# A change to a kernel

A Trainium2 kernel in raw Bass. Each change is traced through the code before it is run; then its result is given, and at the end why.

## The inputs

From the reference program:

~~~python
kernel_name = 'mk_gnn_ffn_d1_gnn_r32_4f9da9'
~~~

The reference program's inputs, by name, type and shape:

~~~text
x: float32 [3125, 256]
src: int32 [53125]
dst: int32 [53125]
L0_gnn_W_self: float32 [256, 256]
L0_gnn_W_neigh: float32 [256, 256]
L0_gnn_b: float32 [256]
L0_ffn_gate_w: float32 [256, 16]
L0_ffn_gate_b: float32 [16]
L0_ffn_w1: float32 [16, 256, 512]
L0_ffn_b1: float32 [16, 512]
L0_ffn_w2: float32 [16, 512, 256]
L0_ffn_b2: float32 [16, 256]
L0_ffn_gamma: float32 [256]
L0_ffn_beta: float32 [256]
~~~

## The kernel

This version passes the check below. Parts that the changes do not touch are left out, as marked.

~~~python
import concourse.bass as bass
from concourse import mybir
from contextlib import ExitStack
N = 3125
D = 256
E = 53125
NEXP = 16
F = 512
EPS = 1e-5
P = 128
KC = D // P
FC = F // P
BT = 125
NB = N // BT
NG = 5
EW = E // BT
GD = 5
NGRP = N // GD
NSEG = 5
BG = BT // GD
QT = 4
NQ = NSEG * P // QT
# ... lines 23 to 29 stand in the diff
UNMATCHED = NSEG * P * P - E
DIV = 4195.0
DIV_BITS = 19
HS = 2 * D + 2
AGGW = N + P
WSS = 16.0
WS1 = 16.0
WS2 = 64.0
NITEM = NEXP + (2 * N - NEXP) // P
SKIP = 1 << 20
ARENA = 8176
# ... lines 41 to 46 stand in the diff
STATS_BEFORE = {2: 2, 9: 3, 15: 4}
WINDOWS_BEFORE = 8
TURN_WINDOWS_BEFORE = 12
TAIL = [2, 4, 6, 6, 4, 3]
TAIL_AT = [sum(TAIL[:q]) for q in range(len(TAIL) + 1)]
NT = len(TAIL)
PIECES = [(b, min(b + 2, TAIL_AT[q + 1])) for q in range(NT) for b in range(TAIL_AT[q], TAIL_AT[q + 1], 2)]
GK = NEXP + 1
PSPLIT = 112
def build(nc, x, src, dst, w_self, w_neigh, gnn_b, gate_w, gate_b, w1, b1, w2, b2, gamma, beta, out):
# ... lines 57 to 61 left out
    with ctx:
        def sb(name, shape, dt=f32):
            return ctx.enter_context(nc.sbuf_tensor(name, shape, dt))
        def sem(name):
            return ctx.enter_context(nc.semaphore(name))
# ... lines 67 to 71 left out
        W1 = sb("W1", [P, NEXP, 2, KC, F], f16)
        W2 = sb("W2", [P, NEXP, 2, FC, D], f16)
        AGG = sb("AGG", [P, KC + 1, AGGW])
# ... lines 75 to 81 left out
        mhalf = sb("mhalf", [P, 8])
# ... lines 83 to 87 left out
        gw = sb("gw", [P, KC, NEXP])
        gb_b = sb("gb_b", [BT, NEXP])
        beta_b = sb("beta_b", [BT, D])
# ... lines 91 to 103 left out
        rstds = sb("rstds", [BT, NB])
# ... lines 105 to 107 left out
        def part(words):
            a = at[0]
            at[0] += words
            assert at[0] <= ARENA, at[0]
            return arena[:, a:a + words]
        w1_f = W1[:, :, :, :, :].rearrange("p e s c f -> p (e s c f)").bitcast(f32)
        w2_f = W2[:, :, :, :, :].rearrange("p e s c f -> p (e s c f)").bitcast(f32)
        agg_f = AGG[:, :, :].rearrange("p k c -> p (k c)")
        LASTW = (NEXP - 1) * KC * F
        X = w2_f[0:BT, 0:NB * D].rearrange("p (b d) -> p b d", d=D)
        H = w2_f[0:BT, NB * D:2 * NB * D].rearrange("p (b d) -> p b d", d=D)
        assert 2 * NB * D <= LASTW
        pro = [0]
        def scratch(words):
            a = pro[0]
            pro[0] += words
            assert pro[0] <= LASTW, pro[0]
# ... lines 125 to 137 left out
        below = [scratch((EW + 1) // 2).bitcast(f16)[:, 0:EW] for _ in range(NSEG)]
# ... lines 139 to 150 left out
        wsnf = scratch(KC * 2 * D).rearrange("p (k d) -> p k d", k=KC)
        wsn = scratch(2 * KC * 2 * D // 2).bitcast(f16).rearrange("p (a k d) -> p a k d", a=2, k=KC)
        brow_f = scratch(2 * D)[0:33, :]
        brow = scratch(D)[0:33, :].bitcast(f16)
        bias_one = scratch(64)[0:33, :].bitcast(f16)[:, 0:BT]
        b1rows = scratch(P)[0:NEXP * FC, :]
        hT = [scratch(2 * KC * P // 2).bitcast(f16).rearrange("p (a k t) -> p a k t", a=2, k=KC) for _ in range(4)]
        stats0 = scratch(NB * 6)[0:BT, :].rearrange("p (b s) -> p b s", s=6)
        mv0 = scratch(NB * 2)[0:BT, :].rearrange("p (b s) -> p b s", s=2)
        rstd0, nmr0, *tmp0 = [scratch(NB)[0:BT, :] for _ in range(4)]
        iota_f = scratch(P)
        lower_f = scratch(BT)[0:BT, :]
        fb_node = scratch(FBT)[0:BT, :].bitcast(i32)
        fb_acc = scratch(D + 1)[0:BT, :]
        fb_deg = scratch(2)[0:BT, :]
        fb_f = w2_f[0:BT, NB * D:NB * D + FBT * (D + P // 2)]
        fb_msg = [fb_f[:, u * D:(u + 1) * D].bitcast(f16) for u in range(FBT)]
        fb_sel = [fb_f[:, FBT * D + u * P // 2:FBT * D + (u + 1) * P // 2].bitcast(f16) for u in range(FBT)]
        assert FBT * (D + P // 2) <= NB * D
        AT = [agg_f[:, v * NB * P // 2:(v + 1) * NB * P // 2].bitcast(f16).rearrange("p (h d) -> p h d", d=P) for v in range(2)]
        assert NB * P <= AGGW
        own = agg_f[0:BT, AGGW:AGGW + NB * D].rearrange("p (b d) -> p b d", d=D)
        row_tok = agg_f[0:BT, AGGW:AGGW + NB * D].bitcast(f16).rearrange("p (b v k c) -> p b v k c", v=2, k=2, c=P)[:, :, 0, :, :]
        row_blk = agg_f[0:BT, AGGW:AGGW + NB * D].bitcast(f16).rearrange("p (b v k c) -> p b v k c", v=2, k=2, c=P)[:, :, 1, :, :]
        HW = part(NB * HS // 2).bitcast(f16).rearrange("p (b w) -> p b w", w=HS)
        edges = part(NQ * QT).bitcast(f16).rearrange("p (q h u) -> p q h u", h=2, u=QT)
        xx = part(2 * D).rearrange("p (a d) -> p a d", d=D)
# ... lines 178 to 186 stand in the diff
        rowi2 = part(2)[0:BT, :].bitcast(i32)
        block1 = part(NB)[0:BT, :]
# ... lines 189 to 206 stand in the diff
        at_e = part(BK * NEXP)[0:BT, :].rearrange("p (b k e) -> p b k e", k=2, e=NEXP)
        eq = part(BK * NITEM // 2)[0:BT, :].bitcast(f16).rearrange("p (j i) -> p j i", i=NITEM)
        itemf = part(BK)[0:BT, :]
        tile_of = part(BK)[0:BT, :].bitcast(i32)
        cnt, ntile, pincl, tile0, upto, scr = [part(NEXP) for _ in range(6)]
        cnti = part(NEXP).bitcast(i32)
        slot_id = part(NITEM)
# ... lines 214 to 218 left out
        xT = part(2 * 2 * KC * P // 2).bitcast(f16).rearrange("p (s a k t) -> p s a k t", s=2, a=2, k=KC)
# ... lines 220 to 222 left out
        hl = part(2 * F // 2).bitcast(f16).rearrange("p (s t) -> p s t", t=F)
        yo = part(4 * D).rearrange("p (s d) -> p s d", d=D)
        WPLACE = 2 * KC * F + 4 * FC * D
        agg_w = agg_f[:, AFTER_GT:AFTER_GT + WPLACE].bitcast(f16)
        w1e = agg_w[:, 0:4 * KC * F].rearrange("p (s a k f) -> p s a k f", s=2, a=2, k=KC)
        w2e = agg_w[:, 4 * KC * F:2 * WPLACE].rearrange("p (s a c d) -> p s a c d", s=4, a=2, c=FC)
        at[0] = 0
        part(4 * D + 4 * P + 2 * FC + 2 * F + 2 * F + 4 * D)
        wstg3 = arena[:, at[0]:at[0] + KC * F]
        wstg4 = agg_f[:, 0:KC * F]
# ... lines 233 to 239 left out
        assert AFTER_GT + WPLACE + D <= (KC + 1) * AGGW
# ... lines 241 to 244 left out
        Z = w2_f[:, 0:NB * 2 * D].rearrange("p (b k d) -> p b k d", k=2, d=D)
# ... lines 246 to 254 left out
        mv3 = [part(TM * 2)[0:BT, :].rearrange("p (b s) -> p b s", s=2) for _ in range(2)]
        rstd3 = [part(TM)[0:BT, :] for _ in range(2)]
        tmp3 = [part(TM)[0:BT, :] for _ in range(2)]
        last_tmp = part(2 * TM)[0:BT, :]
        def xb(lo, hi):
            if hi <= TAIL_AT[2]:
                return XB_EARLY[0:BT, lo:hi, :]
            if hi <= TAIL_AT[4]:
                return XB_MID[0:BT, lo - TAIL_AT[2]:hi - TAIL_AT[2], :]
            return XB_LATE[0:BT, lo - TAIL_AT[4]:hi - TAIL_AT[4], :]
        PS = ctx.enter_context(nc.psum_tensor("PS", [P, 8, 512], f32))
# ... lines 266 to 269 left out
        p_hT = [PS[:, v, 0:KC * P].rearrange("p (k t) -> p k t", t=P)[:, :, 0:BT] for v in range(2)]
        p_hw = [PS[0:BT, 2 + v, :] for v in range(4)]
# ... lines 272 to 276 left out
        p_xT = PS[:, 6, 0:KC * P].rearrange("p (k t) -> p k t", t=P)
# ... lines 278 to 280 left out
        p_xT2 = PS[:, 0, 0:KC * P].rearrange("p (k t) -> p k t", t=P)
# ... lines 282 to 286 left out
        p_x16 = [PS[:, s, 0:256].bitcast(f16).rearrange("p (a k t) -> p a k t", a=2, k=KC) for s in range(2)]
# ... lines 288 to 309 left out
        x_loaded = [sem(f"x_loaded{c}") for c in range(NPRO)]
        x_stats = sem("x_stats")
        rsqrt_steps = sem("rsqrt_steps")
# ... lines 313 to 317 left out
        hw_summed = sem("hw_summed")
# ... lines 319 to 324 left out
        fb_gathered = [sem(f"fb_gathered{u}") for u in range(FBT)]
# ... lines 326 to 329 left out
        fb_moved = sem("fb_moved")
        bounds_made = sem("bounds_made")
        dve_step = sem("dve_step")
        waits_passed = sem("waits_passed")
        loop_open = sem("loop_open")
        oh_ready = sem("oh_ready")
# ... lines 336 to 348 stand in the diff
        xt_lo = sem("xt_lo")
        xx_stored = sem("xx_stored")
        xh_stored = sem("xh_stored")
        xtT_made = sem("xtT_made")
        xtT_copied = sem("xtT_copied")
        logits = sem("logits")
# ... lines 355 to 412 left out
        DMA = 16
        def carry(engine):
            engine.sem_inc(waits_passed, 1)
        def counted_link(engine, signal, base):
            n = [0]
            def link(ins, alone=False):
                n[0] += 1
                ins.then_inc(signal, 1)
                engine.wait_ge(signal, base + n[0])
                if alone:
                    carry(engine)
            return link, n
        def rsqrt(v, link, var, tmp, y, eps=None):
            if eps is None:
                link(v.tensor_scalar(tmp[0], var, EPS, None, ALU.add))
            else:
                link(v.tensor_tensor(tmp[0], var, eps, ALU.add))
            link(v.tensor_scalar(tmp[1].bitcast(i32), tmp[0].bitcast(i32), 1, None, ALU.logical_shift_right))
            link(v.tensor_scalar(y.bitcast(i32), tmp[1].bitcast(i32), -1.0, float(0x5F3759DF), ALU.mult, ALU.add))
            for c in range(3):
                link(v.scalar_tensor_tensor(tmp[1], y, -0.5, y, ALU.mult, ALU.mult))
                link(v.tensor_tensor(tmp[1], tmp[1], tmp[0], ALU.mult))
                link(v.scalar_tensor_tensor(y, tmp[1], 1.5, y, ALU.add, ALU.mult))
        def rsqrt_column(v, link, var, vs, t, y):
            link(v.scalar_tensor_tensor(vs, quads[0:BT, :], var, quads_eps[0:BT, :], ALU.mult, ALU.add))
            link(v.tensor_scalar(t.bitcast(i32), vs[:, 0:1].bitcast(i32), 1, None, ALU.logical_shift_right))
            link(v.tensor_scalar(y.bitcast(i32), t.bitcast(i32), -1.0, float(0x5F3759DF) - 2.0 ** 31, ALU.mult, ALU.add))
            for c in range(3):
                link(v.scalar_tensor_tensor(t, y, vs[:, c:c + 1], y, ALU.mult, ALU.mult))
                link(v.scalar_tensor_tensor(y, t, 3.0, y, ALU.subtract, ALU.mult))
        def run_item(job, n, ahead, m):
            k = n + ahead
            if m is not None:
# ... lines 446 to 448 left out
        def is_last(j):
            return isinstance(j, int) and j == NB - 1
        def is_late(j):
            return isinstance(j, int) and j >= NB - 2
        def in_end(j):
            return isinstance(j, int) and j >= NB - 3
        def xx_of(j):
            return xx2 if is_last(j) else xx
# ... lines 457 to 464 stand in the diff
                bs = slice(PRO_AT[c], PRO_AT[c + 1])
                for ps in HALVES:
                    sp.dma_start(X[ps, bs, :], x_b[ps, bs, :]).then_inc(x_loaded[c], DMA)
            for t, e in ((gw[:, :, :], gate_w.rearrange("(k p) e -> p k e", p=P)),
                         (gb_b[:, :], gate_b.rearrange("(a d) -> a d", a=1).to_broadcast([BT, NEXP])),
                         (beta_b[:, :], beta.rearrange("(a d) -> a d", a=1).to_broadcast([BT, D])),
                         (b1rows, b1.rearrange("e (c f) -> (e c) f", f=P))):
                sp.dma_start(t, e).then_inc(const_loaded, DMA)
            sp.sem_inc(xx_stored, DMA)
            sp.sem_inc(xh_stored, DMA)
            def xx_store(j):
                sp.wait_ge(x1_ready, j + 1)
                sp.dma_start(out[j * BT:(j + 1) * BT, :], xx_of(j)[0:BT, 0, :]).then_inc(xx_stored, DMA)
            def xh_store(j):
# ... lines 479 to 498 stand in the diff
            xx_store(NB - 1)
            xh_store(NB - 1)
            def xb_load(q):
                bs = slice(TAIL_AT[q], TAIL_AT[q + 1])
                for ps in HALVES:
                    sp.dma_start(xb(bs.start, bs.stop)[ps], out_b[ps, bs, :]).then_inc(xb_loaded[q], DMA)
            sp.wait_ge(last_lo, 2)
            sp.wait_ge(x16_made, 4)
            xb_load(0)
            xb_load(1)
            sp.wait_ge(b2_zeroed, 1)
            for g0 in (0, 32, 64):
                sp.dma_start(b2f[g0:g0 + NEXP, :], b2).then_inc(tail_loaded, DMA)
                sp.dma_start(b2f[g0 + NEXP:g0 + GK, :], beta.rearrange("(a d) -> a d", a=1)).then_inc(tail_loaded, DMA)
            sp.dma_start(gamma_b, gamma.rearrange("(a d) -> a d", a=1).to_broadcast([BT, D])).then_inc(tail_loaded, DMA)
            sp.wait_ge(gates_made, 1)
            xb_load(2)
            xb_load(3)
            sp.wait_ge(w2_copied, NITEM)
            for q in range(4, NT):
                xb_load(q)
            for s in range(4):
                sp.wait_ge(yo_out[s], NITEM // 4 * DMA)
            for q in range(NT):
                bs = slice(TAIL_AT[q], TAIL_AT[q + 1])
                for ps in HALVES:
                    sp.dma_start(Z[ps, bs, :, :], z_b[ps, bs, :, :]).then_inc(z_loaded[q], DMA)
            bs = slice(TAIL_AT[NT - 1], NB)
            sp.wait_ge(out_ready, 1)
            for ps in HALVES:
                sp.dma_start(out_b[ps, bs, :], Y[ps, bs, :]).then_inc(last_stored, DMA)
            sp.wait_ge(last_stored, 2 * DMA)
            sp.wait_ge(out_stored, (NT - 1) * 2 * DMA)
        @block.gpsimd
        def _(pool):
# ... lines 534 to 543 left out
            g.memset(bias_one, 1.0).then_inc(consts_made, 1)
            g.memset(mhalf[:, :], -0.5).then_inc(consts_made, 1)
# ... lines 546 to 557 left out
            def node_scales(c):
                bs = slice(PRO_AT[c], PRO_AT[c + 1])
                y, t0, t1 = rstd0[:, bs], tmp0[0][:, bs], tmp0[1][:, bs]
                link, _ = counted_link(pool, rsqrt_steps, 7 * c)
                pool.wait_ge(x_moments, c + 1)
                link(g.tensor_scalar(t0, mv0[:, bs, 1], EPS, None, ALU.add))
                link(g.tensor_tensor(y, t0, mhalf[0:BT, 0:PRO[c]], ALU.pow))
                link(g.tensor_tensor(t1, y, y, ALU.mult))
                link(g.tensor_tensor(t1, t1, t0, ALU.mult))
                link(g.tensor_scalar(t1, t1, -0.5, 1.5, ALU.mult, ALU.add))
                link(g.tensor_tensor(y, y, t1, ALU.mult))
                link(g.tensor_tensor(t1, mv0[:, bs, 0], y, ALU.mult))
                g.tensor_scalar(nmr0[:, bs], t1, -1.0, None, ALU.mult).then_inc(x_stats, 1)
            node_scales(0)
            pool.wait_ge(starts_made, 1)
            for s in range(NSEG):
# ... lines 574 to 580 stand in the diff
            g.memset(HW[:, :, 2 * D:HS], 1.0).then_inc(cleared, 1)
            pool.wait_ge(flag_ready, 1)
            flag = pool.value_load(irregular[0:1, 0:1], min_val=0, max_val=1)
            with pool.If(flag == 1):
                pool.wait_ge(hw_lo, NB)
                pool.wait_ge(h_turned, NB)
                g.dma_start(hw_b, HW[0:BT, :, 0:2 * D]).then_inc(fb_table, DMA)
                g.dma_start(srow, src.rearrange("(p c) -> p c", c=EW)).then_inc(fb_rows, DMA)
                pool.wait_ge(fb_table, DMA)
                with pool.Fori(0, NB) as w:
                    with pool.Fori(0, FB_ROUNDS) as r:
                        pool.wait_ge(fb_staged, FB_ROUNDS * w + r + 1)
                        carry(pool)
                        for u in range(FBT):
                            g.indirect_dma_start(fb_msg[u], None, hw_tab[:, :],
                                                 bass.IndirectOffsetOnAxis(ap=fb_node[:, u:u + 1], axis=0)
                                                 ).then_inc(fb_gathered[u], DMA)
                pool.wait_ge(fb_ended, 1)
            def fetch(n):
                pool.wait_ge(x16_copied, n + 1)
                g.indirect_dma_start(xsr[:, n % 4, :].bitcast(f16), None, xh_tab[:, :],
                                     bass.IndirectOffsetOnAxis(ap=tok_of[:, n:n + 1], axis=0)).then_inc(xs_in[n % 4], DMA)
            def send(n):
# ... lines 604 to 611 stand in the diff
                g.tensor_tensor(xh[0:BT, 1, :], xt, xh[0:BT, 0, :], ALU.subtract).then_inc(xt_lo, 1)
            pool.wait_ge(tok_of_made, 1)
            pool.wait_ge(xx_stored, (NB + 1) * DMA)
            pool.wait_ge(xh_stored, (NB + 1) * DMA)
            for n in range(FETCH_AHEAD):
                fetch(n)
            g.memset(b2f, 0.0).then_inc(b2_zeroed, 1)
# ... lines 619 to 624 left out
            def row_scales(q):
                s, n = q % 2, TAIL[q]
                y, t0, t1 = rstd3[s][:, 0:n], tmp3[0][:, 0:n], tmp3[1][:, 0:n]
                link, _ = counted_link(pool, scale_steps, 5 * q)
# ... lines 629 to 632 left out
                link(g.tensor_tensor(y, t0, mhalf[0:BT, 0:n], ALU.pow))
# ... lines 634 to 649 left out
        def _(act):
# ... lines 651 to 662 left out
            a.activation(wsn[:, 0, :, :], wsnf, ACT.Copy, scale=WSS).then_inc(wsn_hi, 1)
            for k in range(NB + 3):
                b = k
                if b < NB:
                    if b in PRO_AT:
                        act.wait_ge(x_stats, PRO_AT.index(b) + 1)
                    a.activation(H[:, b, :], X[:, b, :], ACT.Identity, bias=nmr0[:, b:b + 1], scale=rstd0[:, b:b + 1]).then_inc(h_made, 1)
                b = k - 1
                if 0 <= b < NB:
                    act.wait_ge(h_turned, b + 1)
                    if b >= 4:
                        act.wait_ge(hw_summed, b - 3)
                    a.activation(hT[b % 4][:, 0, :, 0:BT], p_hT[b % 2], ACT.Copy).then_inc(hT_hi, 1)
                if b == TURN_WINDOWS_BEFORE + 1:
                    act.wait_ge(edges_turned, 1)
                    for h in range(2):
                        a.activation(edges[:, :, h, :], p_edges[h].rearrange("p (q u) -> p q u", u=QT), ACT.Copy).then_inc(edges_out, 1)
                    a.activation(b1T[:, :], p_b1, ACT.Copy).then_inc(b1_out, 1)
                b = k - 3
                if 0 <= b < NB:
                    act.wait_ge(hw_summed, b + 1)
                    a.activation(HW[0:BT, b, 0:D], p_hw[b % 4][:, D:2 * D], ACT.Copy).then_inc(hw_hi, 1)
            def A_evict(j, s):
                if j >= NB:
                    return
                n = min(QT, BG - QT * s)
                act.wait_ge(tiles_done, BG * j + QT * s + n)
                if j >= 2 and s == 0:
# ... lines 691 to 696 stand in the diff
                a.activation(xh[0:BT, 0, :], xx_of(j)[0:BT, 1, :], ACT.Copy).then_inc(xt_hi, 1)
            def xtT_out(j):
                act.wait_ge(xtT_made, j + 2)
                to, of = (xtT2, p_xT2) if is_last(j) else (xtT, p_xT)
                a.activation(to, of[:, :, 0:BT], ACT.Copy).then_inc(xtT_copied, 1)
# ... lines 702 to 729 stand in the diff
                act.wait_ge(last_loaded, 2 * DMA)
                a.activation(w[:, NEXP - 1, 0, :, :].rearrange("p k f -> p (k f)"), src_f, ACT.Copy, scale=scale).then_inc(last_hi, 1)
            act.wait_ge(delta, 1)
            a.activation(ratio[:, :], ratio[:, :], ACT.Exp).then_inc(ratio_made, 1)
            def x_out(s, m):
                n = 4 * m + s
                act.wait_ge(x16_made, n + 1)
                act.wait_ge(l1_done, n + 1)
                a.activation(xT[:, s % 2, :, :, :], p_x16[s % 2], ACT.Copy).then_inc(x16_copied, 1)
            def relu(s, m):
# ... lines 740 to 743 left out
                for c in range(FC):
                    ins = a.activation(hr[:, s % 2, c * P:(c + 1) * P], p_h[s % 2][:, c * P:(c + 1) * P], ACT.Relu,
                                       bias=b1e[:, s % 2, c:c + 1], scale=1.0 / WS1)
                ins.then_inc(relu_done, 1)
            def high(s, m):
# ... lines 749 to 751 left out
                a.activation(hh[:, s % 2, :], hr[:, s % 2, :], ACT.Copy).then_inc(hi_split, 1)
            def weigh(s, m):
# ... lines 754 to 757 left out
                a.activation(yo[:, s, :], p_y[s % 2], ACT.Copy).then_inc(yo_ready, 1)
# ... lines 759 to 766 left out
            for n in range(-3, NITEM):
                act_step(n)
                if n == 9:
                    act.wait_ge(gates_made, 1)
                    for c in (0, 64):
                        a.activation(G3[:, :, c:c + GK], gates, ACT.Copy).then_inc(g3_hi, 1)
            for lo in range(0, NB, 8):
                hi = min(lo + 8, NB)
                act.wait_ge(gT_made, lo // 8 + 1)
                a.activation(gT[:, lo:hi, 0:BT], p_gT[:, lo:hi, 0:BT], ACT.Copy).then_inc(gT_copied, 1)
            act.wait_ge(w1_copied, NITEM)
            for lo, hi in PIECES:
                for b in range(lo, hi):
                    ins = a.activation(diag_r[:, b, :], ident[0:BT, 0:BT], ACT.Copy, scale=ratio[:, b:b + 1])
                ins.then_inc(diag_r_made, 1)
            for q in range(NT - 1):
                act.wait_ge(scales_made, q + 1)
                act.wait_ge(centred, q + 1)
                for b in range(TAIL_AT[q], TAIL_AT[q + 1]):
                    c = b - TAIL_AT[q]
                    ins = a.activation(Y[0:BT, b, :], Z[0:BT, b, 0, :], ACT.Copy, scale=rstd3[q % 2][:, c:c + 1])
                ins.then_inc(normed, 1)
        @block.tensor
        def _(pe):
# ... lines 791 to 797 left out
            def turn_h(b):
                pe.wait_ge(h_made, b + 1)
                if b >= 2:
                    pe.wait_ge(hT_lo, b - 1)
                for k in range(KC):
                    ins = t.transpose(p_hT[b % 2][:, k, :], H[:, b, k * P:(k + 1) * P], ident[0:BT, 0:BT])
                ins.then_inc(h_turned, 1)
            def project(b):
                pe.wait_ge(hT_lo, b + 1)
# ... lines 807 to 817 stand in the diff
                    for s in range(NSEG):
                        t.transpose(p_edges[h][:, s * P:(s + 1) * P], lokey[:, h, s, :], ident16[:, :])
                t.matmul(p_away, n_away16, ones16[:, 0:1], start=True, stop=True)
                pe.wait_ge(const_loaded, 4 * DMA)
                t.transpose(p_b1, b1rows, ident[0:NEXP * FC, 0:NEXP * FC]).then_inc(edges_turned, 1)
            turn_h(0)
# ... lines 824 to 832 left out
            pe.sem_inc(xtT_made, 1)
# ... lines 834 to 836 left out
            with pe.If(flag == 1):
                with pe.Fori(0, NB) as w:
                    with pe.Fori(0, FB_ROUNDS) as r:
                        pe.wait_ge(fb_sel_made, FB_ROUNDS * w + r + 1)
                        for u in range(FBT):
                            pe.wait_ge(fb_gathered[u], DMA * (FB_ROUNDS * w + r + 1))
                            t.matmul(p_fb[:, 0:D], fb_sel[u], fb_msg[u][:, 0:D], start=(u == 0), stop=False)
                            t.matmul(p_fb[:, 0:D], fb_sel[u], fb_msg[u][:, D:2 * D], start=False, stop=(u == FBT - 1))
                            ins = t.matmul(p_fb_deg, fb_sel[u], ones16[0:BT, 0:1], start=(u == 0), stop=(u == FBT - 1))
                        ins.then_inc(fb_summed, 1)
            def build_quad(j, s):
# ... lines 848 to 850 left out
                for g in range(QT * s, min(QT * s + QT, BG)):
                    n = BG * j + g
                    q, u = divmod(n, QT)
# ... lines 854 to 869 left out
            def place(j):
                pe.wait_ge(ohs_made, j + 1)
                pe.wait_ge(cum_made, j + 1)
                t.matmul(p_pos, lower16[:, :], ohs[is_last(j)][:, :], start=True, stop=False)
                t.matmul(p_pos, ones16[0:BT, 0:BT], cum[:, :], start=False, stop=True).then_inc(pos_made, 1)
            def turn_xt(j):
                pe.wait_ge(xt_made, j + 1)
                to = p_xT2 if is_last(j) else p_xT
                for k in range(KC):
                    ins = t.transpose(to[:, k, 0:BT], xx_of(j)[0:BT, 1, k * P:(k + 1) * P], ident[0:BT, 0:BT])
                ins.then_inc(xtT_made, 1)
            def gate(j):
                pe.wait_ge(xtT_copied, j + 1)
                if is_last(j):
                    for k in range(KC):
                        ins = t.matmul(p_lg2, xtT2[:, k, :], gw[:, k, :], start=(k == 0), stop=(k == KC - 1))
                else:
                    pe.wait_ge(logits_out, j + 1)
                    pe.wait_ge(cum_made, j + 1)
                    for k in range(KC):
                        ins = t.matmul(p_lg, xtT[:, k, :], gw[:, k, :], start=(k == 0), stop=(k == KC - 1))
# ... lines 891 to 896 left out
            for i in range(NB):
                for s in range(BQ):
# ... lines 899 to 901 left out
                    if s == 2 and i >= 2:
                        place(i - 2)
# ... lines 904 to 907 left out
            place(NB - 2)
            turn_xt(NB - 1)
            gate(NB - 1)
            place(NB - 1)
# ... lines 912 to 916 left out
            for c in range(NG):
                pe.wait_ge(eq_made, c + 1)
                for j in range(c * CH, (c + 1) * CH):
                    b, k = divmod(j, 2)
# ... lines 921 to 923 left out
            def turn_tok(s, m):
# ... lines 925 to 927 left out
                v = xsr[:, s, :].bitcast(f16).rearrange("p (a k h) -> p a k h", a=2, k=KC)
                for h in range(2):
                    for k in range(KC):
                        ins = t.transpose(p_x16[s % 2][:, h, k, :], v[:, h, k, :], ident16[:, :])
                ins.then_inc(x16_made, 1)
            def up(s, m):
# ... lines 934 to 937 left out
                for c in range(FC):
                    terms = [(wa, xa, k) for wa, xa in ((0, 0), (0, 1), (1, 0)) for k in range(KC)]
                    for y, (wa, xa, k) in enumerate(terms):
                        ins = t.matmul(p_h[s % 2][:, c * P:(c + 1) * P], w1e[:, s % 2, wa, k, c * P:(c + 1) * P],
                                       xT[:, s % 2, xa, k, :], start=(y == 0), stop=(y == len(terms) - 1))
                ins.then_inc(l1_done, 1)
            def down(s, m):
# ... lines 945 to 948 left out
                terms = [(h, wa, c) for h, wa in ((hh, 0), (hh, 1), (hl, 0)) for c in range(FC)]
                for y, (h, wa, c) in enumerate(terms):
                    ins = t.matmul(p_y[s % 2], h[:, s % 2, c * P:(c + 1) * P], w2e[:, s, wa, c, :],
                                   start=(y == 0), stop=(y == len(terms) - 1))
# ... lines 953 to 967 left out
            for lo in range(0, NB, 8):
                for b in range(lo, min(lo + 8, NB)):
# ... lines 970 to 973 left out
            CHUNK_OF = [max(q for q in range(NT) if TAIL_AT[q] <= lo) for lo, hi in PIECES]
            AHEAD = 6
            def residual(i):
                lo, hi = PIECES[i]
                pe.wait_ge(diag_made, i + 1)
                pe.wait_ge(gT_copied, -(-NB // 8) if i >= 4 else min(-(-hi // 8), -(-NB // 8)))
# ... lines 980 to 982 left out
                for b in range(lo, hi):
                    p = p_sum[i % 8][:, b - lo, :]
                    t.matmul(p, diag[:, b, :], xb(lo, hi)[:, b - lo, :], start=(b == lo), stop=False)
                    t.matmul(p, gT[:, b, 0:BT], b2s, start=False, stop=False)
            def second_expert(i):
                lo, hi = PIECES[i]
                pe.wait_ge(diag_r_made, i + 1)
                pe.wait_ge(z_loaded[CHUNK_OF[i]], 2 * DMA)
                for b in range(lo, hi):
                    ins = t.matmul(p_sum[i % 8][:, b - lo, :], diag_r[:, b, :], Z[0:BT, b, 1, :], start=False, stop=(b == hi - 1))
# ... lines 993 to 1000 left out
        def _(dve):
            v = nc.vector
            link, n0 = counted_link(dve, dve_step, 0)
# ... lines 1004 to 1006 left out
            for c in range(3):
                v.memset(quads[:, c:c + 1], 64.0 / 4 ** c)
                v.memset(quads_eps[:, c:c + 1], 64.0 / 4 ** c * EPS)
            def x_moments_of(c):
# ... lines 1011 to 1014 left out
                for b in range(PRO_AT[c], PRO_AT[c + 1]):
                    ins = v.bn_aggr(mv0[:, b, :], stats0[:, b, :])
# ... lines 1017 to 1032 left out
            def window_keys():
                dve.wait_ge(win_loaded, 2 * NSEG * DMA)
                v.tensor_scalar(blk, swin, DIV, None, ALU.mult)
                link(v.tensor_tensor(local, dwin, bound.unsqueeze(2).to_broadcast([P, NSEG, P]), ALU.subtract))
# ... lines 1037 to 1044 left out
            def hT_low(b):
                dve.wait_ge(hT_hi, b + 1)
                v.tensor_tensor(hT[b % 4][:, 1, :, 0:BT], p_hT[b % 2], hT[b % 4][:, 0, :, 0:BT], ALU.subtract).then_inc(hT_lo, 1)
            def own_row(b):
                dve.wait_ge(hw_hi, b + 1)
                v.scalar_tensor_tensor(own[:, b, :], p_hw[b % 4][:, 0:D], 1.0 / WSS, X[:, b, :], ALU.mult, ALU.add).then_inc(own_made, 1)
            def hw_low(b):
                v.tensor_tensor(HW[0:BT, b, D:2 * D], p_hw[b % 4][:, D:2 * D], HW[0:BT, b, 0:D], ALU.subtract).then_inc(hw_lo, 1)
# ... lines 1053 to 1057 left out
            v.scalar_tensor_tensor(wsn[:, 1, :, :], wsnf, WSS, wsn[:, 0, :, :], ALU.mult, ALU.subtract).then_inc(wsn_made, 1)
            link(v.tensor_scalar(brow, brow_f, WSS, None, ALU.mult))
            v.scalar_tensor_tensor(brow[32:33, :], brow_f[32:33, :], WSS, brow[32:33, :], ALU.mult, ALU.subtract).then_inc(brow_made, 1)
# ... lines 1061 to 1076 left out
            with dve.If(flag == 1):
# ... lines 1078 to 1082 left out
                with dve.Fori(0, NB) as w:
# ... lines 1084 to 1088 left out
                    with dve.Fori(0, FB_ROUNDS) as r:
                        dve.wait_ge(fb_added, FB_ROUNDS * w + r + 1)
                        carry(dve)
                        v.tensor_copy(fb_node, srow[:, bass.ds(FBT * r, FBT)]).then_inc(fb_staged, 1)
                        for u in range(FBT):
                            ins = v.tensor_scalar(fb_sel[u], iota16[0:BT, :], dfar[:, bass.ds(FBT * r + u, 1)], None, ALU.is_equal)
# ... lines 1095 to 1113 left out
            dve.sem_inc(loop_open, 1)
            def onehots(q):
                if q >= ORING:
                    dve.wait_ge(tiles_done, QT * (q - ORING + 1))
                v.tensor_tensor(oh[q % ORING][:, :, :, :], table[:, :, :].unsqueeze(1).to_broadcast([P, 2, P, QT]),
                                edges[:, q, :, :].unsqueeze(2).to_broadcast([P, 2, P, QT]), ALU.is_equal).then_inc(oh_ready, 1)
            def batches_of(j):
                if j >= NB:
                    return []
                first = -(-BG * j // QT)
                return list(range(first, -(-BG * (j + 1) // QT)))
# ... lines 1125 to 1133 stand in the diff
                link(v.tensor_scalar(deg[:, 0:1], p_deg[j % 2], 1.0, WSS, ALU.max, ALU.mult))
                link(v.reciprocal(deg[:, 1:2], deg[:, 0:1]))
                if not is_last(j):
                    dve.wait_ge(xx_stored, DMA * (j + 1))
# ... lines 1138 to 1153 stand in the diff
            def gate_out(j):
                dve.wait_ge(logits, j + 1)
                v.tensor_tensor(lg[:, :], p_lg2 if is_last(j) else p_lg, gb_b[:, :], ALU.add).then_inc(logits_out, 1)
                dve.wait_ge(logits_out, j + 2)
                dve.wait_ge(top_out, 2 * j + 2)
                v.max(m8[:, :], lg[:, :]).then_inc(top_step, 1)
# ... lines 1160 to 1168 left out
            def pick(j):
# ... lines 1170 to 1173 left out
                v.tensor_tensor(ohs[is_last(j)][:, :], o[:, 0, :], o[:, 1, :], ALU.add).then_inc(ohs_made, 1)
            def place_rows(j):
# ... lines 1176 to 1180 left out
                if not is_last(j):
# ... lines 1182 to 1194 left out
            for q in batches_of(0):
                onehots(q)
            for i in range(NB):
                todo = batches_of(i + 1)
                if i >= 2:
                    gate_out(i - 2)
                    pick(i - 2)
                for q in todo[0:2]:
                    onehots(q)
                if i >= 1:
                    x1_norm(i - 1)
# ... lines 1206 to 1221 stand in the diff
            place_rows(NB - 2)
            gate_out(NB - 1)
            pick(NB - 1)
            dve.wait_ge(top_out, 2 * NB + 2)
            v.tensor_tensor(ratio[:, :], val[:, :, 1], val[:, :, 0], ALU.subtract).then_inc(delta, 1)
            place_rows(NB - 1)
# ... lines 1228 to 1234 left out
            link(v.tensor_tensor(tile0, pincl, ntile, ALU.subtract))
# ... lines 1236 to 1251 left out
            for c, (w, src_f, scale) in enumerate(((W1, wstg4, WS1), (W2, wstg3, WS2))):
                dve.wait_ge(last_hi, c + 1)
                whl = w[:, NEXP - 1, :, :, :].rearrange("p a k f -> p a (k f)")
                v.scalar_tensor_tensor(whl[:, 1, :], src_f, scale, whl[:, 0, :], ALU.mult, ALU.subtract).then_inc(last_lo, 1)
# ... lines 1256 to 1264 left out
            def gate_rows(part):
                if part == 0:
                    dve.wait_ge(ratio_made, 1)
                    dve.wait_ge(g3_zeroed, 1)
                    v.tensor_scalar(pairs[:, :, 0, :], ohf[:, :, 0, :], WS2, None, ALU.mult)
                    link(v.tensor_scalar(epsr[:, :], ratio[:, :], 1.0, WS2, ALU.add, ALU.mult))
                if part == 1:
                    link(v.scalar_tensor_tensor(pairs[:, :, 1, :], ohf[:, :, 1, :], WS2, ratio[:, :].unsqueeze(2).to_broadcast([BT, NB, NEXP]),
# ... lines 1273 to 1275 left out
                if part == 3:
                    link(v.tensor_tensor(rstds[:, :], rstds[:, :], epsr[:, :], ALU.mult))
                    v.tensor_scalar(gates[:, :, NEXP], rstds[:, :], -1.0, None, ALU.mult)
                    v.scalar_tensor_tensor(epsr[:, :], epsr[:, :], EPS, epsr[:, :], ALU.mult, ALU.mult).then_inc(gates_made, 1)
            def gate_low():
                dve.wait_ge(g3_hi, 2)
                v.tensor_tensor(G3[:, :, 32:32 + GK], gates, G3[:, :, 0:GK], ALU.subtract).then_inc(g3_made, 1)
            def load_w(s, m):
# ... lines 1284 to 1286 left out
                v.tensor_copy(w1e[:, s % 2, :, :, :].rearrange("p a k f -> p (a k f)"),
                              W1[:, bass.ds(e, 1), :, :, :].rearrange("p e a k f -> p (e a k f)")).then_inc(w1_copied, 1)
# ... lines 1289 to 1292 left out
                v.tensor_copy(w2e[:, s, :, :, :].rearrange("p a c d -> p (a c d)"),
                              W2[:, bass.ds(e, 1), :, :, :].rearrange("p e a c d -> p (e a c d)")).then_inc(w2_copied, 1)
            def split(s, m):
                n = 4 * m + s
                dve.wait_ge(hi_split, n + 1)
                v.tensor_tensor(hl[:, s % 2, :], hr[:, s % 2, :], hh[:, s % 2, :], ALU.subtract).then_inc(h_split, 1)
            dve.wait_ge(last_lo, 2)
            dve.wait_ge(w_lo, NPIECE)
# ... lines 1301 to 1313 left out
            v.tensor_tensor(b2s[64:96, :], b2f[64:96, :], b2s[64:96, :], ALU.subtract).then_inc(b2_made, 1)
            dve.wait_ge(l2_done, NITEM + 2)
            for lo, hi in PIECES:
                for b in range(lo, hi):
                    ins = v.tensor_scalar(diag[:, b, :], ident[0:BT, 0:BT], rstds[:, b:b + 1], None, ALU.mult)
                ins.then_inc(diag_made, 1)
            i = 0
            for q in range(NT):
# ... lines 1322 to 1324 left out
                for lo, hi in PIECES:
                    if b0 <= lo < b0 + n:
                        dve.wait_ge(p_made, i + 1)
                        zs = Z[0:BT, lo:hi, 0, :]
                        v.tensor_tensor(zs, zs, p_sum[i % 8][:, 0:hi - lo, :], ALU.add).then_inc(summed, 1)
# ... lines 1330 to 1336 left out
                for c in range(n):
                    ins = v.bn_aggr(mv3[s][:, c, :], stats3[0:BT, c, :])
# ... lines 1339 to 1343 left out
                for c in range(n):
                    ins = v.scalar_tensor_tensor(z[:, c, 0, :], z[:, c, 0, :], mv3[s][:, c, 0:1], gamma_b, ALU.subtract, ALU.mult)
# ... lines 1346 to 1367 left out
~~~

## The check

Each version is built for the chip and then run in the instruction-level simulator with its race detector on. The run must end, and the outputs must be finite and agree with the reference within bounds. A version can fail by a data race, a semaphore race, a deadlock, NaN or inf, wrong values, a read of memory that it has not written, or a refusal by the build. The simulator fills memory that was never written with NaN and refuses most reads of bytes that still belong to an earlier tile.

## Change 1, to the kernel above

~~~diff
--- before.py
+++ after.py
@@ -23,7 +23,7 @@
 NBATCH = -(-NGRP // QT)
 BQ = -(-BG // QT)
 ORING = 3
-FBT = 17
+FBT = 5
 FB_ROUNDS = EW // FBT
 FAR = 8192.0
 LOW = 1562
@@ -41,6 +41,7 @@
 NPIECE = 4 * (NEXP - 1)
 PIECE = KC * F // 2
 FETCH_AHEAD = 6
+STAGES = 4
 PRO = [3, 6, 7, 6, 3]
 PRO_AT = [sum(PRO[:c]) for c in range(len(PRO) + 1)]
 NPRO = len(PRO)
@@ -178,9 +179,11 @@
         xh = part(D).bitcast(f16).rearrange("p (a d) -> p a d", d=D)
         xtT = part(KC * BT).rearrange("p (k t) -> p k t", t=BT)
         stats = part(6)[0:BT, :]
-        mv = part(2)[0:BT, :]
+        mv = part(4)[0:BT, :].rearrange("p (v s) -> p v s", s=2)
+        nmr = part(2)[0:BT, :]
+        sc = [part(1)[0:BT, :] for _ in range(2)]
         deg = part(2)[0:BT, :]
-        rstd, *tmp = [stats[:, c:c + 1] for c in range(3)]
+        _, *tmp = [stats[:, c:c + 1] for c in range(3)]
         scaled_var = part(3)[0:BT, :]
         picked = part(2 * NEXP)[0:BT, :].rearrange("p (k e) -> p k e", e=NEXP)
         idx2, pos2, row2 = [part(2)[0:BT, :] for _ in range(3)]
@@ -189,18 +192,27 @@
         xx2 = agg_f[:, NB * P // 2:NB * P // 2 + 2 * D].rearrange("p (a d) -> p a d", d=D)
         xtT2 = agg_f[:, NB * P // 2 + 2 * D:NB * P // 2 + 2 * D + KC * BT].rearrange("p (k t) -> p k t", t=BT)
         oh = [oh_extra] + [w1_f[:, LASTW + v * P * QT:LASTW + (v + 1) * P * QT].bitcast(f16).rearrange("p (h j u) -> p h j u", h=2, u=QT) for v in range(2)]
-        stage = [w2_f[:, LASTW + v * PIECE:LASTW + (v + 1) * PIECE] for v in range(2)]
+        def piece_place(n):
+            e, c = divmod(n, 4)
+            w = W1 if c < 2 else W2
+            return w[:, e, :, :, :].rearrange("p a k f -> p a (k f)")[:, :, (c % 2) * PIECE:(c % 2 + 1) * PIECE]
+        def stage_of(n):
+            later = n + STAGES
+            if later >= NPIECE + 2:
+                later = NPIECE + n % 2
+            if later >= NPIECE:
+                later += 2
+            return piece_place(later).bitcast(f32)
         def weight_piece(n):
             e, c = divmod(n, 4)
-            w, t, scale = (W1, w1, WS1) if c < 2 else (W2, w2, WS2)
-            hl = w[:, e, :, :, :].rearrange("p a k f -> p a (k f)")[:, :, (c % 2) * PIECE:(c % 2 + 1) * PIECE]
+            t, scale = (w1, WS1) if c < 2 else (w2, WS2)
             if c < 2:
-                there = t[e, c * P:(c + 1) * P, :]
-                here = stage[n % 2]
+                there = t[e, c * P:(c + 1) * P, :].rearrange("p (a f) -> p a f", a=2)
             else:
                 there = t[e, (c - 2) * 2 * P:(c - 1) * 2 * P, :].rearrange("(c p) d -> p c d", p=P)
-                here = stage[n % 2].rearrange("p (c d) -> p c d", d=D)
-            return hl, scale, there, here
+            place = piece_place(n)
+            hi, lo = [place[:, a, :].rearrange("p (c d) -> p c d", c=2) for a in range(2)]
+            return hi, lo, scale, there, stage_of(n)
         BK = NB * 2
         CH = BK // NG
         at[0] = 1400
@@ -336,13 +348,16 @@
         tiles_done = sem("tiles_done")
         A_out = sem("A_out")
         agg_done = sem("agg_done")
-        w_loaded = [sem(f"w_loaded{v}") for v in range(2)]
+        w_loaded = [sem(f"w_loaded{v}") for v in range(STAGES)]
         w_hi = sem("w_hi")
         w_lo = sem("w_lo")
         last_loaded = sem("last_loaded")
         last_hi = sem("last_hi")
         last_lo = sem("last_lo")
         x1_made = sem("x1_made")
+        mv_made = sem("mv_made")
+        x1_scaled = sem("x1_scaled")
+        late_scaled = sem("late_scaled")
         xt_made = sem("xt_made")
         x1_ready = sem("x1_ready")
         xt_hi = sem("xt_hi")
@@ -457,8 +472,13 @@
         block = ctx.enter_context(nc.Block())
         SLOTS = 3
         def slot_piece(i, r):
-            n = SLOTS * i + r
-            return n if n < NPIECE else None
+            if i < 1 or i > 21:
+                return None
+            if i == 20:
+                return NPIECE - 3 if r == 0 else None
+            if i == 21:
+                return NPIECE - 3 + r if r > 0 else None
+            return SLOTS * (i - 1) + r
         @block.sync
         def _(sp):
             for c in range(NPRO):
@@ -479,20 +499,28 @@
                 sp.wait_ge(xt_lo, j + 1)
                 sp.dma_start(xh_tab[j * BT:(j + 1) * BT, :].rearrange("p (a d) -> p a d", a=2), xh[0:BT, :, :]).then_inc(xh_stored, DMA)
             def weight_load(n):
-                if n is None:
+                if n is None or n >= NPIECE:
                     return
-                _, _, there, here = weight_piece(n)
-                if n >= 2:
+                _, _, _, there, here = weight_piece(n)
+                if n >= STAGES:
+                    sp.wait_ge(w_hi, n - STAGES + 1)
+                if n + STAGES >= NPIECE + 2:
                     sp.wait_ge(w_lo, n - 1)
-                sp.dma_start(here, there).then_inc(w_loaded[n % 2], DMA)
-            for i in range(NB):
-                weight_load(slot_piece(i, 0))
-                weight_load(slot_piece(i, 1))
-                if i >= 1:
-                    xx_store(i - 1)
-                weight_load(slot_piece(i, 2))
-                if i >= 1:
-                    xh_store(i - 1)
+                sp.dma_start(here, there).then_inc(w_loaded[n % STAGES], DMA)
+            def next_load(i, r):
+                n = STAGES + SLOTS * (i - 1) + r
+                if i == 21 and r < 2:
+                    return NPIECE - 2 + r
+                return n if n < NPIECE - 2 else None
+            sp.wait_ge(loop_open, 1)
+            for n in range(STAGES):
+                weight_load(n)
+            for i in range(1, NB):
+                weight_load(next_load(i, 0))
+                weight_load(next_load(i, 1))
+                xx_store(i - 1)
+                weight_load(next_load(i, 2))
+                xh_store(i - 1)
             sp.wait_ge(agg_done, NB)
             sp.dma_start(wstg4.rearrange("p (k f) -> p k f", f=F), w1[NEXP - 1, :, :].rearrange("(k p) f -> p k f", p=P)).then_inc(last_loaded, DMA)
             sp.dma_start(wstg3.rearrange("p (c d) -> p c d", d=D), w2[NEXP - 1, :, :].rearrange("(c p) d -> p c d", p=P)).then_inc(last_loaded, DMA)
@@ -574,7 +602,9 @@
                 for win, e in ((dwin, dst), (swin, src)):
                     g.indirect_dma_start(win[:, s, :], None, e.rearrange("(a b) -> a b", b=1),
                                          bass.IndirectOffsetOnAxis(ap=starts[:, s:s + 1], axis=0)).then_inc(win_loaded, DMA)
-            for c in range(1, NPRO):
+                if 1 <= s <= 2:
+                    node_scales(s)
+            for c in range(3, NPRO):
                 node_scales(c)
             for v in range(2):
                 g.memset(AT[v][:, :, BT:P], 0.0).then_inc(cleared, 1)
@@ -604,8 +634,23 @@
                 pool.wait_ge(yo_ready, n + 3)
                 g.indirect_dma_start(z_tab[:, :], bass.IndirectOffsetOnAxis(ap=meta_of[:, n:n + 1], axis=0),
                                      yo[:, n % 4, :], None, bounds_check=2 * N - 1, oob_is_err=False).then_inc(yo_out[n % 4], DMA)
-            for j in (NB - 2, NB - 1):
+            link, _ = counted_link(pool, rsqrt_steps, 7 * NPRO)
+            for j in range(NB):
                 x1, xt = xx_of(j)[0:BT, 0, :], xx_of(j)[0:BT, 1, :]
+                if not is_late(j):
+                    y, m = rstds[:, j:j + 1], mv[:, j % 2, :]
+                    pool.wait_ge(mv_made, j + 1)
+                    link(g.tensor_scalar(sc[0], m[:, 1:2], EPS, None, ALU.add))
+                    link(g.tensor_tensor(y, sc[0], mhalf[0:BT, 0:1], ALU.pow))
+                    link(g.tensor_tensor(sc[1], y, y, ALU.mult))
+                    link(g.tensor_tensor(sc[1], sc[1], sc[0], ALU.mult))
+                    link(g.tensor_scalar(sc[1], sc[1], -0.5, 1.5, ALU.mult, ALU.add))
+                    link(g.tensor_tensor(y, y, sc[1], ALU.mult))
+                    link(g.tensor_tensor(sc[1], m[:, 0:1], y, ALU.mult))
+                    g.tensor_scalar(nmr[:, j % 2:j % 2 + 1], sc[1], -1.0, None, ALU.mult).then_inc(x1_scaled, 1)
+                    pool.wait_ge(xt_made, j + 1)
+                    g.tensor_tensor(x1, x1, beta_b[:, :], ALU.add).then_inc(x1_ready, 1)
+                    continue
                 pool.wait_ge(xt_made, j + 1)
                 g.tensor_tensor(x1, x1, beta_b[:, :], ALU.add).then_inc(x1_ready, 1)
                 pool.wait_ge(xt_hi, j + 1)
@@ -691,6 +736,16 @@
                     act.wait_ge(agg_done, j - 1)
                 a.activation(AT[j % 2][:, :, QT * GD * s:QT * GD * s + n * GD].rearrange("p h (g l) -> p h g l", l=GD),
                              p_A[(BQ * j + s) % 4][:, 0:n * BT].rearrange("p (g h l) -> p h g l", h=NB, l=GD), ACT.Copy).then_inc(A_out, 1)
+            def xt_make(j):
+                if is_late(j):
+                    act.wait_ge(late_scaled, j - NB + 3)
+                else:
+                    act.wait_ge(x1_scaled, j + 1)
+                if not is_last(j):
+                    act.wait_ge(xtT_made, j + 1)
+                    act.wait_ge(xt_lo, j)
+                a.activation(xx_of(j)[0:BT, 1, :], xx_of(j)[0:BT, 0, :], ACT.Identity, bias=nmr[:, j % 2:j % 2 + 1],
+                             scale=rstds[:, j:j + 1]).then_inc(xt_made, 1)
             def xt_high(j):
                 act.wait_ge(xt_made, j + 1)
                 act.wait_ge(xh_stored, DMA * (j + 1))
@@ -702,28 +757,32 @@
             def weight_high(n):
                 if n is None:
                     return
-                hl, scale, _, _ = weight_piece(n)
-                act.wait_ge(w_loaded[n % 2], DMA * (n // 2 + 1))
-                a.activation(hl[:, 0, :], stage[n % 2], ACT.Copy, scale=scale).then_inc(w_hi, 1)
+                hi, _, scale, _, stage = weight_piece(n)
+                act.wait_ge(w_loaded[n % STAGES], DMA * (n // STAGES + 1))
+                if n >= STAGES:
+                    act.wait_ge(w_lo, n - STAGES + 1)
+                a.activation(hi, stage, ACT.Copy, scale=scale).then_inc(w_hi, 1)
             act.wait_ge(cleared, 3)
             for s in range(BQ):
                 A_evict(0, s)
             act.wait_ge(loop_open, 1)
             for i in range(NB):
+                weight_high(slot_piece(i, 0))
                 A_evict(i + 1, 0)
                 A_evict(i + 1, 1)
-                weight_high(slot_piece(i, 0))
                 A_evict(i + 1, 2)
+                weight_high(slot_piece(i, 1))
                 A_evict(i + 1, 3)
                 if i >= 1:
+                    xt_make(i - 1)
                     xt_high(i - 1)
-                weight_high(slot_piece(i, 1))
                 A_evict(i + 1, 4)
+                weight_high(slot_piece(i, 2))
                 if i >= 1:
                     xtT_out(i - 1)
                 A_evict(i + 1, 5)
-                weight_high(slot_piece(i, 2))
                 A_evict(i + 1, 6)
+            xt_make(NB - 1)
             xt_high(NB - 1)
             xtT_out(NB - 1)
             for c, (w, src_f, scale) in enumerate(((W1, wstg4, WS1), (W2, wstg3, WS2))):
@@ -807,11 +866,10 @@
                 if b >= 4:
                     pe.wait_ge(own_made, b - 3)
                     pe.wait_ge(hw_lo, b - 3)
-                t.matmul(p_hw[b % 4], bias_one, brow, start=True, stop=False)
-                terms = [(ha, wa, k) for ha, wa in ((0, 0), (1, 0), (0, 1)) for k in range(KC)]
+                terms = [(ha, wa, k) for ha, wa in ((0, 0), (0, 1), (1, 0)) for k in range(KC)]
                 for y, (ha, wa, k) in enumerate(terms):
-                    ins = t.matmul(p_hw[b % 4], hT[b % 4][:, ha, k, 0:BT], wsn[:, wa, k, :], start=False, stop=(y == len(terms) - 1))
-                ins.then_inc(hw_summed, 1)
+                    t.matmul(p_hw[b % 4], hT[b % 4][:, ha, k, 0:BT], wsn[:, wa, k, :], start=(y == 0), stop=False)
+                t.matmul(p_hw[b % 4][:, 0:D], bias_one, brow[:, 0:D], start=False, stop=True).then_inc(hw_summed, 1)
             def turn_windows():
                 pe.wait_ge(edges_made, 1)
                 for h in range(2):
@@ -1125,9 +1183,9 @@
             def weight_low(n):
                 if n is None:
                     return
-                hl, scale, _, _ = weight_piece(n)
+                hi, lo, scale, _, stage = weight_piece(n)
                 dve.wait_ge(w_hi, n + 1)
-                v.scalar_tensor_tensor(hl[:, 1, :], stage[n % 2], scale, hl[:, 0, :], ALU.mult, ALU.subtract).then_inc(w_lo, 1)
+                v.scalar_tensor_tensor(lo, stage, scale, hi, ALU.mult, ALU.subtract).then_inc(w_lo, 1)
             def x1_norm(j):
                 x1, xt = xx_of(j)[0:BT, 0, :], xx_of(j)[0:BT, 1, :]
                 dve.wait_ge(agg_done, j + 1)
@@ -1138,16 +1196,14 @@
                 v.scalar_tensor_tensor(x1, p_x1[j % 2], deg[:, 1:2], own[:, j, :], ALU.mult, ALU.add).then_inc(x1_made, 1)
                 dve.wait_ge(x1_made, j + 1)
                 link(v.bn_stats(stats, x1))
-                link(v.bn_aggr(mv, stats))
-                rsqrt_column(v, link, mv[:, 1:2], scaled_var, tmp[0], rstd)
-                if not is_last(j):
-                    dve.wait_ge(xtT_made, j + 1)
-                    dve.wait_ge(xt_lo, j)
-                v.tensor_scalar(xt, x1, mv[:, 0:1], rstd, ALU.subtract, ALU.mult).then_inc(xt_made, 1)
-                link(v.tensor_copy(rstds[:, j:j + 1], rstd))
-                if not is_late(j):
-                    dve.wait_ge(xt_made, j + 1)
-                    v.tensor_tensor(x1, x1, beta_b[:, :], ALU.add).then_inc(x1_ready, 1)
+                if j >= 2 and not is_late(j):
+                    dve.wait_ge(x1_scaled, j - 1)
+                v.bn_aggr(mv[:, j % 2, :], stats).then_inc(mv_made, 1)
+                if is_late(j):
+                    dve.wait_ge(mv_made, j + 1)
+                    dve.wait_ge(x1_scaled, j - 1 if j - 1 < NB - 2 else NB - 2)
+                    rsqrt_column(v, link, mv[:, j % 2, 1:2], scaled_var, tmp[0], rstds[:, j:j + 1])
+                    v.scalar_tensor_tensor(nmr[:, j % 2:j % 2 + 1], mv[:, j % 2, 0:1], -1.0, rstds[:, j:j + 1], ALU.mult, ALU.mult).then_inc(late_scaled, 1)
             def xt_low(j):
                 dve.wait_ge(xt_hi, j + 1)
                 v.tensor_tensor(xh[0:BT, 1, :], xx_of(j)[0:BT, 1, :], xh[0:BT, 0, :], ALU.subtract).then_inc(xt_lo, 1)
@@ -1206,16 +1262,18 @@
                 weight_low(slot_piece(i, 0))
                 for q in todo[2:4]:
                     onehots(q)
+                weight_low(slot_piece(i, 1))
+                for q in todo[4:5]:
+                    onehots(q)
                 if i >= 2:
                     place_rows(i - 2)
-                for q in todo[4:5]:
+                for q in todo[5:6]:
                     onehots(q)
-                weight_low(slot_piece(i, 1))
+                weight_low(slot_piece(i, 2))
                 if i >= 1 and not is_late(i - 1):
                     xt_low(i - 1)
-                for q in todo[5:]:
+                for q in todo[6:]:
                     onehots(q)
-                weight_low(slot_piece(i, 2))
             gate_out(NB - 2)
             pick(NB - 2)
             x1_norm(NB - 1)
~~~

### Trace

1. Hunks in order.
- `FBT` 17→5. `STAGES = 4`.
- Arena: `mv` becomes two slots, `nmr` and `sc` are new, `rstd` is dropped.
- `stage` is replaced by `piece_place`/`stage_of`, with f32 staging inside W1/W2.
- Semaphores: `w_loaded` has four, plus `mv_made`, `x1_scaled`, `late_scaled`.
- `slot_piece` is renumbered. SP's load loop waits `loop_open` and uses `next_load`.
- Pool: `node_scales(1)` and `(2)` move between window gathers. Pool makes `rstds`/`nmr` and adds beta for non-late j.
- ScalarE: `xt_make` is new, and `weight_high` moves and gains a wait.
- PE: the bias matmul goes last and covers 0:D only.
- VectorE: `weight_low` and `x1_norm` change, and the onehots slices are reordered.

2. Fallback sizes. EW = 3125·17/125 = 425, and 425/5 = 85 rounds exactly. Every per-round `fb_` count goes by FBT or FB_ROUNDS in the printed lines. Scratch only shrinks.

3. Arena, in words from 0: HW 25·514/2 = 6425, edges 640 → 7065, xx 512 → 7577, xh 256 → 7833, xtT 250 → 8083, stats 6 → 8089, mv 4 → 8093, nmr 2, sc 2 → 8097, deg 2, scaled_var 3 → 8102, picked 32 → 8134, three pairs 6, rowi2 2, block1 25 → 8167. `ARENA` is 8176, so 9 words (36 bytes) per partition remain, if nothing unseen precedes HW.

4. Staging addresses. PIECE = 512 f16. `piece_place` is [P,2,512] f16, and its f32 view is [P,2,256], 512 words. `there` for c<2 is [128,2,256]; for c≥2 it is [128,2,256] too. `hi` and `lo` are [128,2,256]. Offsets are even, so the view is aligned. n=0 stages in place 4 and n=55 in place 59. n=56 gives 60 → 62, n=57 gives 63, n=58 gives 62 and n=59 gives 63. Places 62 and 63 are W2 expert 15; `oh[1]` and `oh[2]` sit in W1 expert 15. They are disjoint.

5. Can `hi(n)` overwrite stage n−4 while it is read? Place n is stage n−4. `act.wait_ge(w_lo, n - STAGES + 1)` asks that lo(n−4) be done, and lo(n−4) itself waited `w_hi`. For n=0..3 there is no such stage. Can load 58 overwrite stage 62 of piece 56? `n + STAGES >= NPIECE + 2` holds, and the wait is w_lo ≥ 57, which is lo(56). Load 59 waits 58, which is lo(57).

6. The `w_loaded` counts. Load n on semaphore n%4 waits w_hi ≥ n−3, so hi(n−4) has already passed the previous full 16. The Trainium skill's page on DMA warns that two DMAs in flight on one semaphore can fill each other's count; here only one is in flight per semaphore.

7. Piece numbering. i=1 gives 0,1,2; i=10 gives 27,28,29; i=19 gives 54,55,56; i=20 gives 57; i=21 gives 58,59. Loads: 0..3 first, then i=1: 4,5,6, up to i=18: 55,56,57, then i=21: 58,59. Each appears once.

8. Is there a cycle through loads? SP at i waits successively for hi of the three slots of i. The hi at i need loads issued at i−2 (r=2) and i−1 (r=0,1). At i=21, load 58 needs hi(54) and lo(56), from i=19. hi(59) needs lo(55). VectorE's low for slot 1 comes after `todo[2:4]`, and ScalarE's hi slot 1 comes after A_evict 2, at most group 25j+11, inside todo[0:3]. Slot 2 follows A_evict 4, at most group 25j+19, inside todo[0:5]; VectorE has issued todo[0:6]. No circle.

9. Do early loads hit prologue data? They start after `sp.wait_ge(loop_open, 1)`, and `dve.sem_inc(loop_open, 1)` closes the VectorE prologue. X is last read by `own_row`, whose blocks 0 to 20 PE waits for (`own_made`) before the last `hw_summed`; hT, wsn and bias_one are covered by `hw_summed` → `hw_hi`, which `own_row` waits. Some scratch users are in left-out lines, so this is only partly shown.

10. Pool scales. `node_scales` makes 7 links each, so five reach 35 = 7·NPRO, the new base. j adds 7 links. x1_scaled is on the last op, after y is linked. Could moving node_scales(2) before gathers 3 and 4 deadlock? `STATS_BEFORE = {2: 2, ...}` names moments 2 before block 2, and `WINDOWS_BEFORE = 8` suggests window_keys comes later, so x_moments 3 should not need win_loaded.

11. `mv` slots. For 2≤j≤22 VectorE waits x1_scaled ≥ j−1, which covers pool's read of j−2. Late j has no such wait before `bn_aggr`; is that open? j=23 passes xx_stored ≥ 24·16, so store 22 finished, which waited x1_ready 23, and pool signals that after all scales through 22. j=24 skips xx_stored, but follows j=23 on VectorE, so slot 0 (j=22) is already read. The same chain covers nmr: xt_made 23 precedes x1_ready 23. For pool's nmr write at j, pool had waited xt_made ≥ j in its previous turn.

12. `xt_make`. xt's previous readers: PE turn (j−1) by xtT_made ≥ j+1, the low subtraction by xt_lo ≥ j, xt_high on ScalarE itself and complete before xt_lo. x1 gets beta only after xt_made; bn_stats is before mv_made. x1_norm(j+1) waits the store. The last j uses xx2, and agg_done 25 frees AT[1]. `late_scaled` 1 and 2 match j−NB+3. x1_scaled targets 22 and 23 are reachable, with 23 increments in all. The form (x·rstd − mean·rstd) equals the removed one.

13. Removed lines: VectorE's xtT_made/xt_lo waits moved to ScalarE; the rstds copy is replaced by direct writes. gate_rows on VectorE later reads pool's columns, after its own x1_scaled ≥ 23.

14. PE and xt_made. xt_made now needs ScalarE past A_evict(i+1,3). If PE ran turn_xt(i−1) before quad 3 of i+1, this would be a cycle. Those call sites are left out. ScalarE's xtT_out after A_evict 4 fits a turn at quad 4 or later, but does not prove it.

15. Bias matmul. The first term has start=True over all 512 columns, so the bias onto 0:D accumulates. The skill's PSUM page says last_mm has no observable effect, and `second_expert` already stops on half a bank. hw_summed rides on the last matmul. Columns D:2D need a zero bias; its fill is unseen, but a self-half bias fits the layer, where `own` takes 0:D.

16. Legality. Pool touches SBUF only, and pow with mhalf is used already. ScalarE Identity with [BT,1] bias and scale matches the prologue.

17. Weighing. No printed line yields a fault. The riskiest new access is the staging DMA inside live weight areas, closed by `act.wait_ge(w_lo, n - STAGES + 1)` and, for loads 58 and 59, by `sp.wait_ge(w_lo, n - 1)`. Remaining doubt lies with the hidden turn_xt position and hidden scratch readers. The forecast is a pass.

Verdict before the run: it passes the check (chance of passing: 77 in 100).

### Result

The version passed the check. It also gave the right result on a Trainium2 chip.

## Why change 1 passed

A near version deadlocked:

~~~text
DeadlockException: Deadlock detected!
simulate(): machine quiescent with 38 timeline(s) still parked — deadlock:
  core 0 I-11679: parked on SemWait { wait: SyncWait { sync_type: semaphore, id: 173, ant_name: Some("xx_stored"), wait_mode: sem_ge_imm, wait_value: Some(320), wait_reg: None }, receive_overhead_ns: 7 }
  core 0 I-2385: parked on SemWait { wait: SyncWait { sync_type: semaphore, id: 153, ant_name: Some("tiles_done"), wait_mode: sem_ge_imm, wait_value: Some(537), wait_reg: None }, receive_overhead_ns: 8 }
[cut]
~~~

From that version to this one:

~~~diff
--- before.py
+++ after.py
@@ -473,6 +473,11 @@
         SLOTS = 3
         def slot_piece(i, r):
-            n = SLOTS * (i - 1) + r
-            return n if 0 <= n < NPIECE else None
+            if i < 1 or i > 21:
+                return None
+            if i == 20:
+                return NPIECE - 3 if r == 0 else None
+            if i == 21:
+                return NPIECE - 3 + r if r > 0 else None
+            return SLOTS * (i - 1) + r
         @block.sync
         def _(sp):
@@ -503,12 +508,17 @@
                     sp.wait_ge(w_lo, n - 1)
                 sp.dma_start(here, there).then_inc(w_loaded[n % STAGES], DMA)
+            def next_load(i, r):
+                n = STAGES + SLOTS * (i - 1) + r
+                if i == 21 and r < 2:
+                    return NPIECE - 2 + r
+                return n if n < NPIECE - 2 else None
             sp.wait_ge(loop_open, 1)
             for n in range(STAGES):
                 weight_load(n)
             for i in range(1, NB):
-                weight_load(STAGES + SLOTS * (i - 1))
-                weight_load(STAGES + SLOTS * (i - 1) + 1)
+                weight_load(next_load(i, 0))
+                weight_load(next_load(i, 1))
                 xx_store(i - 1)
-                weight_load(STAGES + SLOTS * (i - 1) + 2)
+                weight_load(next_load(i, 2))
                 xh_store(i - 1)
             sp.wait_ge(agg_done, NB)
~~~

The weak point is the end of the weight pipeline. Load 59 reuses the stage of piece 57, so `sp.wait_ge(w_lo, n - 1)` asks for 58 increments, that is lo(57).

In the near version SP issues load 59 at i=19, ahead of `xx_store(18)`, while lo(57) stands in VectorE's trip i=20, behind `x1_norm(19)`. That call waits xx_stored ≥ 16·20 = 320, which needs store 18: a circle. The message parks on exactly 320. Its other wait, `tiles_done` 537 = 25·21+12, fits ScalarE's `A_evict(21, 2)`: by then VectorE has issued only `todo[0:2]` (batches 132 and 133), enough for 536 tiles. The cut message does not name every link, but these numbers fit.

Here `if i == 21 and r < 2` puts loads 58 and 59 at i=21. lo(56) belongs to i=19 and lo(57) to i=20, and `x1_norm(19)` needs only store 18, already issued. `slot_piece` must move too. With hi(58) left at i=20, ScalarE would hold it before `xt_make(19)`, which SP's `xx_store(19)` needs before SP can reach i=21 (not run).

The rule comes from the code: each engine issues its waits in order, so no wait may stand ahead of the store that its own signal depends on. Simulator and chip both passed.

The trace in hindsight. The forecast was right. Step 8 decided it, with step 7's schedule: load 58 needs "lo(56), from i=19", and both late loads sit at i=21. Step 5 supplies load 59's need, lo(57). Yet step 8 never set these waits against `xx_store` and `xx_stored`, the link that closed the near version's circle, so "No circle" was correct but its argument was incomplete. Step 17 named the staging overwrite as the main risk rather than this order.



Steps 9, 10, 14 and 15 rested on left-out lines or a guess: scratch readers, the place of `window_keys`, the place of `turn_xt`, and the zero half of the bias. The pass settles the `turn_xt` and stats orders against deadlock, and shows the bias change gives right values for this input.

To carry over. When a change makes a load on a shared in-order queue wait for a later piece's completion, check the last pieces by trip number: the awaited work must not sit behind a wait for a store that the same queue issues after that load.
